# A change to a kernel

A Trainium2 kernel in raw Bass. Each change is traced through the code before it is run; then its result is given, and at the end why.

## The inputs

From the reference program:

~~~python
kernel_name = 'mk_adaln_ffn_d4_seqx_r4_4dc4d3'
~~~

The reference program's inputs, by name, type and shape:

~~~text
x: float32 [32, 64, 1024]
cond_512: float32 [32, 128]
L0_cond_weights: float32 [4, 64, 64, 3]
L0_cond_biases: float32 [4, 64]
L0_cond_mod_w: float32 [4, 64, 128]
L0_cond_mod_b: float32 [4, 64]
L0_ffn_weight: float32 [1024, 1024]
L0_ffn_bias: float32 [1024]
L1_cond_weights: float32 [4, 64, 64, 3]
L1_cond_biases: float32 [4, 64]
L1_cond_mod_w: float32 [4, 64, 128]
L1_cond_mod_b: float32 [4, 64]
L1_ffn_base_w: float32 [1024, 1024]
L1_ffn_base_b: float32 [1024]
L1_ffn_A: float32 [64, 1024]
L1_ffn_B: float32 [16, 1024, 64]
L1_ffn_router_w: float32 [16, 1024]
L2_cond_weights: float32 [4, 64, 64, 3]
L2_cond_biases: float32 [4, 64]
L2_cond_mod_w: float32 [4, 64, 128]
L2_cond_mod_b: float32 [4, 64]
L2_ffn_W_base: float32 [1024, 1024]
L2_ffn_b_base: float32 [1024]
L2_ffn_W_router: float32 [8, 1024]
L2_ffn_b_router: float32 [8]
L2_ffn_lora_A: float32 [8, 1024, 16]
L2_ffn_lora_B: float32 [8, 16, 1024]
L3_cond_weights: float32 [4, 64, 64, 3]
L3_cond_biases: float32 [4, 64]
L3_cond_mod_w: float32 [4, 64, 128]
L3_cond_mod_b: float32 [4, 64]
L3_ffn_U1: float32 [1024, 256]
L3_ffn_V1: float32 [256, 5504]
L3_ffn_U2: float32 [2752, 256]
L3_ffn_V2: float32 [256, 1024]
L3_ffn_b1: float32 [5504]
L3_ffn_b2: float32 [1024]
~~~

## The kernel

This version passes the check below. Parts that the changes do not touch are left out, as marked.

~~~python
import itertools
from contextlib import ExitStack
import numpy as np
import concourse.bass as bass
from concourse import mybir
F32 = mybir.dt.float32
F32R = mybir.dt.float32r
BF16 = mybir.dt.bfloat16
I32 = mybir.dt.int32
U32 = mybir.dt.uint32
ALU = mybir.AluOpType
ACT = mybir.ActivationFunctionType
AX_X = mybir.AxisListType.X
AX_XY = mybir.AxisListType.XY
RED = bass.bass_isa.ReduceOp
DEPTH = 4
P = 128
B = 32
C = 64
L = 1024
NP = B // 2
KB = L // P
HALF = 512
STYLE = 128
NCONV = 4
TAPS = 3
W_SCALE = 1.0 / float(np.sqrt(C * TAPS ** 2))
EPS = 1e-8
FP8_MAX = 448.0
R1, E1 = 64, 16
R2, E2 = 16, 8
RANK, INTER = 256, 2752
NIB = (INTER + P - 1) // P
LAST_I = INTER - (NIB - 1) * P
SMALL = {1: R1 + E1, 2: E2 + E2 * R2}
# ... lines 36 to 41 stand in the diff
        eng.wait_ge(sem, value)
class Steps:
    def __init__(self, sem):
        self.sem, self.n = sem, 0
    def __call__(self, eng, ins):
        self.n += 1
        ins.then_inc(self.sem, 1)
        eng.wait_ge(self.sem, self.n)
def pairs_of(t, h):
    return t.rearrange("p (n two) -> p two n", two=2)[:, h, :]
def outer(t, n):
    return t.unsqueeze(2).broadcast_to([t.shape[0], t.shape[1], n])
def outer2(t, m, n):
    return t.unsqueeze(2).unsqueeze(3).broadcast_to([t.shape[0], t.shape[1], m, n])
def by_planes(t):
    return t.rearrange("p (m s) -> p s m", s=2)
def in_planes(t):
    return t.rearrange("p (s m) -> p s m", s=2)
def over_pairs(eng, iteration):
    iteration(0, True, 3)
    with eng.Fori(1, NP - 3) as p:
        iteration(p, False, 3)
    for ahead in (2, 1, 0):
        iteration(NP - 1 - ahead, False, ahead)
def carry_over(g, dst, src, one):
    for _ in src.shape[2:]:
        one = one.unsqueeze(2)
    return g.tensor_tensor(dst, src, one.broadcast_to(src.shape), ALU.mult)
def take_edges(g, XE, p, row, one):
    planes = in_planes(row)
    carry_over(g, XE[:, bass.ds(p, 1), 0, 2:XW].rearrange("p a (m s) -> p (a s) m", s=2), planes[:, :, 0:4],
               one)
    return carry_over(g, XE[:, bass.ds(p, 1), 2, 0:XW - 2].rearrange("p a (m s) -> p (a s) m", s=2),
                      planes[:, :, HALF - 4:HALF], one)
class Constants:
    def __init__(self, tile):
        self.XE = tile("XE", [P, NP, 3, XW])
# ... lines 79 to 81 left out
        self.s_x, self.s_u, self.s_p, self.s_v = (tile(n, [P, DEPTH, B]) for n in ("s_x", "s_u", "s_p", "s_v"))
        self.a2e, self.be2e, self.a3e, self.be3e, self.dem3e = (
            tile(n, [P, DEPTH, B]) for n in ("a2e", "be2e", "a3e", "be3e", "dem3e"))
        self.in0, self.a1, self.be1 = (tile(n, [P, DEPTH, NP]) for n in ("in0", "a1", "be1"))
        self.edge2 = tile("edge2", [P, DEPTH, B, 2])
        self.Z = tile("Z", [P, DEPTH, TAPS, C])
        self.c_part = [tile("c_hi", [P, CW], F32R), tile("c_lo", [P, CW], F32R)]
        self.xin = tile("xin", [P, 2, HALF])
# ... lines 90 to 99 left out
def program(nc, d, xs):
    with ExitStack() as root:
# ... lines 102 to 107 left out
        ps = root.enter_context(nc.psum_tensor("ps", [P, 8, HALF], F32))
        K = Constants(lambda name, shape, dt=F32: root.enter_context(nc.sbuf_tensor(name, shape, dt)))
        packs = packed(xs[4])
        nbuf = 0
        for layer in range(DEPTH):
            with ExitStack() as keep:
                kept = {}
                def keep_sb(name, shape, dt):
                    kept[name] = keep.enter_context(nc.sbuf_tensor(f"{name}_{layer}", shape, dt))
                if layer == 0:
# ... lines 118 to 122 left out
                    keep_sb("xpl", [P, 2, HALF], F32)
# ... lines 124 to 127 left out
                if layer == 3:
                    keep_sb("pt_hi", [P, 2, B * C], F32R)
                    keep_sb("pt_lo", [P, 2, B * C], F32R)
# ... lines 131 to 143 left out
def prepare(nc, d, x_src, packs, K, kept, sem, steps, ps):
    with ExitStack() as ctx:
        def sb(name, shape, dt=F32):
            return ctx.enter_context(nc.sbuf_tensor("p_" + name, shape, dt))
        style = sb("style", [P, B])
# ... lines 149 to 154 left out
        S = sb("S", [P, DEPTH, NCONV, B])
        S2 = sb("S2", [P, DEPTH, NCONV, B])
        var = sb("var", [P, DEPTH, NCONV, B])
        std = sb("std", [P, DEPTH, NCONV, B])
        dem = sb("dem", [P, DEPTH, NCONV, B])
        tmp = sb("tmp", [P, DEPTH, NCONV, B])
# ... lines 161 to 175 left out
        lo, hi, both = slice(0, C), slice(C, P), slice(0, P)
# ... lines 177 to 180 left out
        def _(sp):
# ... lines 182 to 195 left out
            sp.dma_start(K.XE[:, :, 0, 2:XW], rows[:, :, 0:XW - 2]).then_inc(sem("l0_xe_loaded"), 16)
            sp.dma_start(K.XE[:, :, 2, 0:XW - 2], rows[:, :, L - XW + 2:L]).then_inc(sem("l0_xe_loaded"), 16)
# ... lines 198 to 208 left out
        def _(pe):
            pe.wait_ge(style_loaded, n_style)
            for l in range(DEPTH):
                for i in range(NCONV):
                    k = (l * NCONV + i) * B
                    last = nc.tensor.matmul(ps[:, 5, k:k + B], mod_w[:, l, i, :, :].rearrange("s h c -> s (h c)"),
                                            style[:, :], start=True, stop=True)
            last.then_inc(style_ps, 1)
            pe.wait_ge(c3_ready, 1)
            for l in range(DEPTH):
                for t in range(2):
                    k = (2 * l + t) % 4 * P
                    last = nc.tensor.transpose(ps[:, 7 if l < 2 else 4, k:k + P],
                                               c_full[:, l, C3 + t * P:C3 + (t + 1) * P], K.ident[:, :])
                if l % 2:
                    last.then_inc(c3t_ps, 1)
            pe.wait_ge(demod_in, 1)
            for l in range(DEPTH):
                for i in range(NCONV):
                    k = (l * NCONV + i) * B
                    last = nc.tensor.matmul(ps[:, 6, k:k + B], wsq[:, l, i, :, :].rearrange("p h c -> p (h c)"),
                                            S2[0:C, l, i, :], start=True, stop=True)
            last.then_inc(demod_ps, 1)
        @block.scalar
        def _(act):
# ... lines 234 to 241 left out
            def copy(dst, src):
                return nc.scalar.activation(dst, src, ACT.Copy)
# ... lines 244 to 260 left out
            for h, rows in enumerate((lo, hi)):
                for t in range(TAPS):
                    copy(sec(C1, t, rows, h * C, h * C + C), wT[rows, :, 0, t, :])
            for half in range(2):
                act.wait_ge(c3t_ps, half + 1)
                last = copy(c_full[:, 2 * half:2 * half + 2, CT:CT + 2 * P],
                            ps[:, 4 if half else 7, :].rearrange("p (l c) -> p l c", l=2))
            last.then_inc(act_built, 1)
# ... lines 269 to 273 left out
            nc.scalar.activation(K.c_part[0][:, :], c_full[:, 0, :], ACT.Copy).then_inc(hi0_ready, 1)
        @block.vector
        def _(dve):
            def step(ins):
                steps["dve"](dve, ins)
# ... lines 279 to 284 left out
            step(v.tensor_tensor(S[:, :, :, :].rearrange("p l i b -> p (l i) b"),
                                 ps[:, 5, :].rearrange("p (k b) -> p k b", b=B),
                                 outer(mod_b[:, :, :].rearrange("p l i -> p (l i)"), B), ALU.add))
# ... lines 288 to 297 left out
            def put(dst, *terms):
                if len(terms) == 1:
                    step(v.tensor_copy(dst, terms[0]))
                    return
                step(v.tensor_tensor(dst, terms[0], terms[1], ALU.add))
                for t in terms[2:]:
                    step(v.tensor_tensor(dst, dst, t, ALU.add))
# ... lines 305 to 310 left out
            for tap in range(-1, 2):
                for par in range(2):
                    put(sec(CU, tap + 1, both, par * C, par * C + C), *up(both, upn, par, tap))
                put(sec(UT, 0, lo, (2 - tap) * C, (3 - tap) * C), *up(lo, upt, 0, tap))
                put(sec(UT, 0, hi, (3 - tap) * C, (4 - tap) * C), *up(hi, upt, 1, tap))
# ... lines 316 to 325 left out
            def times_bias(dst, t, i, factor):
                step(v.scalar_tensor_tensor(dst, t, factor, outer(K.cbias[:, :, i], B), ALU.mult, ALU.mult))
# ... lines 328 to 330 left out
            step(v.tensor_tensor(K.s_u[:, :, :], dem[:, :, 0, :], dem[:, :, 1, :], ALU.mult))
# ... lines 332 to 335 left out
            for h in range(2):
                rows = slice(C * h, C * h + C)
                step(v.tensor_copy(K.in0[rows, :, :], halves(S[rows, :, 0, :])[:, :, h, :]))
                step(v.tensor_copy(K.a1[rows, :, :], halves(K.s_u[rows, :, :])[:, :, h, :]))
# ... lines 340 to 348 left out
            v.tensor_tensor(K.c_part[1][:, :], c_full[:, 0, :], K.c_part[0][:, :].bitcast(F32), ALU.subtract)
        @block.gpsimd
        def _(pool):
            def step(ins):
                steps["pool"](pool, ins)
# ... lines 354 to 361 left out
            def copy(dst, src):
                step(g.tensor_copy(dst, src))
            def add(dst, a, b):
                step(g.tensor_tensor(dst, a, b, ALU.add))
# ... lines 366 to 383 left out
def conv_phase(nc, layer, d, x_src, x_dst, pack, K, kept, sem, steps, ps):
    g0 = NP * layer
    n = layer + 1
    r0 = g0 - NP
    lay = f"l{layer}_"
    with_ffn = layer in (1, 2)
    with ExitStack() as ctx:
        def sb(name, shape, dt=F32):
            return ctx.enter_context(nc.sbuf_tensor(lay + name, shape, dt))
        def sb2(name, shape):
            return [sb(name + "_hi", shape, F32R), sb(name + "_lo", shape, F32R)]
        XE, ones, ident, c_part, c_raw, xin, Z = K.XE, K.ones, K.ident, K.c_part, K.c_raw, K.xin, K.Z[:, layer]
        s_x, s_u, s_p, s_v, a2e, be2e, a3e, be3e, dem3e, in0, a1, be1, edge2, cbias = (
            t[:, layer] for t in (K.s_x, K.s_u, K.s_p, K.s_v, K.a2e, K.be2e, K.a3e, K.be3e, K.dem3e, K.in0, K.a1,
                                  K.be1, K.edge2, K.cbias))
        EY = sb("EY", [P, 3, 2, B])
        Xs = sb2("x", [P, 2, HALF + 2])
        Us = sb2("u", [P, 2, HALF + 4])
        Zs = sb2("z", [P, 2, TAPS, C])
        As = sb2("a", [P, 2, 4 * C])
        Gs = sb2("g", [P, 2, HALF])
        if layer == 0:
# ... lines 406 to 409 left out
            qv = sb("qv", [P, HALF])
            qm = sb("qm", [P, HALF])
        else:
            stage = sb("stage", [P, SLOTS, KB * SMALL[2] if layer == 2 else L])
        if with_ffn:
            carrier = sb("carrier", [P, 3])
            bias = sb("bias", [P, L])
            wsp = sb2("w", [P, KB, L])
# ... lines 418 to 420 left out
        if layer == 3:
            u1sp = sb2("u1", [P, KB, RANK])
            pr = sb("pr", [P, RANK])
        if layer == 1:
            iota = sb("iota", [P, E1])
            top = sb("top", [P, 8])
            nmax = sb("nmax", [P, 1])
            ex = sb("ex", [P, E1])
            esum = sb("esum", [P, 1])
            prob = sb("prob", [P, E1])
            index = sb("index", [P, 8], U32)
            indexf = sb("indexf", [P, 2])
            den = sb("den", [P, 2])
            pick = sb("pick", [P, 2])
        if layer == 2:
            rank = sb("rank", [P, E2])
            router_bias = sb("router_bias", [P, E2])
            logit = sb("logit", [P, E2])
            cum = [sb(f"cum{i}", [P, 4 + E2]) for i in range(4)]
            sup = sb("sup", [P, E2])
            tau = sb("tau", [P, 4])
            gate = sb("gate", [P, E2])
            hg = sb("hg", [P, E2, R2])
            gsp = sb2("gt", [P, P])
            bsp = sb2("b", [P, L])
        with ExitStack() as early:
            def sb_early(name, shape, dt=F32):
# ... lines 448 to 467 stand in the diff
            m_dram = d["ffn1_m" if layer == 1 else "ffn2_m"].rearrange("(k p) o -> p k o", p=P)
            chunks.append((m_dram, msp, KB * SMALL[layer]))
            for k in range(KB):
                chunks.append((w_dram[k], [t[:, k, :] for t in wsp], L))
        if layer == 2:
            chunks.append((d["ffn2_b"], [t[:, :] for t in bsp], L))
        if layer == 3:
            u_dram = d["ffn3_u1"].rearrange("(a k p) o -> a p k o", p=P, a=2)
            for a in range(2):
                chunks.append((u_dram[a], [t[:, a * 4:a * 4 + 4, :] for t in u1sp], 4 * RANK))
        counts = (0, KB + 1, KB + 2, 2)
        ch0 = sum(counts[:layer])
        pool0 = sum(min(c, POOL_CHUNKS) for c in counts[:layer])
        w0_dram = d["ffn0_w"].rearrange("(k p) o -> k p o", p=P)
        def staged(k):
            src, dst, width = chunks[k]
            flat = stage[:, k % SLOTS, 0:width]
            if len(dst[0].shape) == 3:
                flat = flat.rearrange("p (k o) -> p k o", k=dst[0].shape[1])
            return flat
        def loads_of(k):
            return sum((c - k % SLOTS + SLOTS - 1) // SLOTS for c in counts[1:layer]) + k // SLOTS + 1
        def wait_lo(eng, k):
            if k < POOL_CHUNKS:
                eng.wait_ge(lo_by_pool, pool0 + k + 1)
            else:
# ... lines 494 to 500 left out
        g_done, gh_ready, gl_ready = sem("g_done"), sem("gh_ready"), sem("gl_ready")
# ... lines 502 to 529 left out
        def _(sp):
# ... lines 531 to 576 left out
            else:
                load_next(1, 2 * g0 + 2)
# ... lines 579 to 586 left out
            def iteration(p, first, ahead):
                if layer == 0:
                    if not first:
                        sp.wait_ge(side[2], p)
                    sp.dma_start(stage[:, 0, 0:HALF],
# ... lines 592 to 594 left out
                if ahead > 1 and layer == 0:
                    spread(p + 2, 2 * (g0 + p) + 4)
                    if ahead > 2:
                        load_natural(p + 3)
                elif ahead > 1:
                    load_next(p + 2, 2 * (g0 + p) + 4)
# ... lines 601 to 606 left out
            if layer == 2:
                sp.wait_ge(xl_ready, 2 * (g0 + NP))
# ... lines 609 to 613 left out
        def _(pe):
            def edges_u():
                pe.wait_ge(xe_ready, n)
                k = 0
                for t in range(TAPS):
                    for ws, ms in PASSES:
                        mm = nc.tensor.matmul(
                            ps[:, 3, 0:NP * 3 * UW].rearrange("p (n k) -> p n k", k=UW),
                            c_part[ws][:, C1 + t * P:C1 + (t + 1) * P],
                            XEs[ms][:, :, :, t:t + UW].rearrange("p n s k -> p (n s) k"),
                            start=(k == 0), stop=(k == 8))
                        k += 1
                mm.then_inc(e0_done, 1)
            def edges_p():
                pe.wait_ge(ue_ready, n)
                for h in range(2):
                    rows = slice(h * C, h * C + C)
                    k = 0
                    for t in range(TAPS):
                        for ws, ms in PASSES:
                            mm = nc.tensor.matmul(
                                ps[:, 5 + h, 0:NP * 3 * PW].rearrange("p (n k) -> p n k", k=PW),
                                c_part[ws][rows, CU + t * P:CU + (t + 1) * P], UEs[ms][rows, :, t:t + PW],
                                start=(k == 0), stop=(k == 8))
                            k += 1
                mm.then_inc(e1_done, 1)
            def edges_v():
                pe.wait_ge(pe_ready, n)
                for h in range(2):
                    k = 0
                    for t in range(2):
                        for ws, ms in PASSES:
                            mm = nc.tensor.matmul(
                                ps[:, 5 + h, 0:NP * 3 * PW].rearrange("p (n k) -> p n k", k=PW),
                                c_part[ws][:, C3 + t * P:C3 + (t + 1) * P],
                                PEs[ms][:, h, :].rearrange("p (n k) -> p n k", k=PW + 1)[:, :, t:t + PW],
                                start=(k == 0), stop=(k == 5))
                            k += 1
                mm.then_inc(e2_done, 1)
            def edges_y():
                pe.wait_ge(ve_ready, n)
                k = 0
                for t in range(4):
                    for ws, ms in PASSES:
                        moving = VEs[ms].rearrange("p (b s k) -> p s k b", s=3, k=9)[:, :, t:t + 3:2, :]
                        mm = nc.tensor.matmul(
                            ps[:, 7, 0:6 * B].rearrange("p (s m b) -> p s m b", s=3, m=2),
                            c_part[ws][:, C4 + t * P:C4 + (t + 1) * P], moving,
                            start=(k == 0), stop=(k == 11))
                        k += 1
                mm.then_inc(e3_done, 1)
            def conv0(p):
                for h in range(2):
                    pe.wait_ge(xl_ready, 2 * (g0 + p) + h + 1)
                    wait_pos(pe, gl_ready if h == 0 else ul_ready, 2 * (g0 + p))
                    k = 0
                    for t in range(2):
                        for ws, ms in PASSES:
                            mm = nc.tensor.matmul(ps[:, h, :], c_part[ws][:, B0 + t * P:B0 + (t + 1) * P],
                                                  Xs[ms][:, h, t:t + HALF], start=(k == 0), stop=(k == 5))
                            k += 1
                    mm.then_inc(c0_done, 1)
            def weights_a(p):
                pe.wait_ge(zl_ready, 2 * (g0 + p) + 2)
                wait_pos(pe, gl_ready, 2 * (g0 + p) - 1)
                k = 0
                for t in range(2):
                    for ws, ms in PASSES:
                        mm = nc.tensor.matmul(
                            ps[:, 2, :].rearrange("p (h k c) -> p h k c", h=2, c=C)[:, :, 1 - t:4 - t, :],
                            c_part[ws][:, CT + t * P:CT + (t + 1) * P], Zs[ms][:, :, :, :],
                            start=(k == 0), stop=(k == 5), skip_group_check=True)
                        k += 1
                mm.then_inc(a_done, 1)
            def weights_g(p):
                for h in range(2):
                    if h == 0:
                        pe.wait_ge(al_ready, 2 * (g0 + p) + 2)
                    else:
# ... lines 693 to 704 stand in the diff
                for h in range(2):
                    pe.wait_ge(gl_ready, 2 * (g0 + p) + h + 1)
                    pe.wait_ge(ul_ready, 2 * (g0 + p) + h + 1)
                    if h == 0:
                        wait_pos(pe, hh_ready, g0 + p)
                        wait_pos(pe, hl_ready, g0 + p)
                    k = 0
                    for q in range(-1, 3):
                        at = (4 - 2 * q) * C
                        for ws, ms in PASSES:
                            mm = nc.tensor.matmul(ps[:, 3 + h, :], Gs[ws][:, h, at:at + P],
                                                  Us[ms][:, h, 1 + q:1 + q + HALF], start=(k == 0), stop=(k == 11))
                            k += 1
                    mm.then_inc(m_done, 1)
            def transpose_h(p):
                for h in range(2):
                    pe.wait_ge(hs_patched, 2 * (g0 + p) + h + 1)
                    for k in range(4):
                        mm = nc.tensor.transpose(ps[:, 3 + h, k * P:(k + 1) * P],
                                                 hs[:, h, k * P:(k + 1) * P], ident[:, :])
                mm.then_inc(t_done, 1)
            def ffn(p):
                pe.wait_ge(hl_ready, g0 + p + 1)
                first = isinstance(p, int) and p == 0
                if with_ffn and not first:
                    pe.wait_ge(small_read, r0 + p)
# ... lines 731 to 735 left out
                for b in range(KB):
                    if first and layer == 3 and b % 4 == 0:
                        wait_lo(pe, b // 4)
                    if layer == 3:
                        for ws, ms in PASSES:
                            mm = nc.tensor.matmul(ps[:, 7, 0:RANK], hsp[ws][:, b, :], u1sp[ms][:, b, :],
                                                  start=(k == 0), stop=(k == 3 * KB - 1))
                            k += 1
                    else:
                        for ws, m in ((0, 2 * SMALL[layer]), (1, SMALL[layer])):
                            mm = nc.tensor.matmul(ps[:, 7, 0:m], hsp[ws][:, b, :], both_m[:, b, 0:m],
                                                  start=(k == 0), stop=(k == 2 * KB - 1), skip_group_check=True)
                            k += 1
                mm.then_inc(small_done, 1)
# ... lines 750 to 754 left out
                for b in range(KB):
# ... lines 756 to 761 left out
                    for ws, ms in PASSES:
                        for o in range(2):
                            mm = nc.tensor.matmul(ps[:, 5 + o, :], hsp[ws][:, b, :],
                                                  wsp[ms][:, b, o * HALF:(o + 1) * HALF],
                                                  start=(k == 0), stop=(layer == 1 and k == 3 * KB - 1))
                        k += 1
                if layer == 2:
# ... lines 769 to 771 left out
                    for k, (ws, ms) in enumerate(PASSES):
                        for o in range(2):
                            mm = nc.tensor.matmul(ps[:, 5 + o, :], gsp[ws][:, :],
                                                  bsp[ms][:, o * HALF:(o + 1) * HALF],
                                                  start=False, stop=(k == 2))
                mm.then_inc(ffn_done, 1)
            def transpose_p(p):
                pe.wait_ge(side[0], side0[0] + p + 1)
                for r in range(2):
                    mm = nc.tensor.transpose(ps[:, 7, (2 + r) * P:(3 + r) * P], pr[:, r * P:(r + 1) * P], ident[:, :])
                mm.then_inc(side[1], 1)
# ... lines 783 to 815 left out
            if layer == 3:
                transpose_p(NP - 1)
        @block.scalar
        def _(act):
            def column(t, p, h):
                return t[:, bass.ds(2 * p + h, 1)]
            def split_x(p):
                act.wait_ge(x_loaded, x0 + x_dmas * (p + 1))
                wait_pos(act, c0_done, 2 * (g0 + p))
                for h in range(2):
                    nc.scalar.activation(Xs[0][:, h, 1:HALF + 1], xin[:, h, :], ACT.Copy,
                                         scale=column(s_x, p, h)).then_inc(xh_ready, 1)
            def split_z(p):
                wait_pos(act, a_done, g0 + p)
                for h in range(2):
                    nc.scalar.activation(Zs[0][:, h, :, :], Z[:, :, :], ACT.Copy,
                                         scale=column(s_v, p, h)).then_inc(zh_ready, 1)
            def read_a(p):
                act.wait_ge(a_done, g0 + p + 1)
                for h in range(2):
                    nc.scalar.activation(As[0][:, h, :], ps[:, 2, h * 4 * C:(h + 1) * 4 * C], ACT.Copy,
                                         scale=column(s_p, p, h)).then_inc(ah_ready, 1)
            def read_u(p):
                for h in range(2):
                    act.wait_ge(c0_done, 2 * (g0 + p) + h + 1)
                    nc.scalar.activation(Us[0][:, h, 1:HALF + 1], ps[:, h, :], ACT.Copy).then_inc(uh_ready, 1)
# ... lines 842 to 849 stand in the diff
                    nc.scalar.activation(hs[:, h, :], ps[:, 3 + h, :], ACT.Identity,
                                         bias=EY[:, 1, 0, bass.ds(h * NP + p, 1)],
                                         scale=dem3e[:, bass.ds(h * NP + p, 1)]).then_inc(hs_ready, 1)
            def split_h(p):
                act.wait_ge(t_done, g0 + p + 1)
                if layer > 0:
                    dst = hsp[0][:, :, :]
                else:
                    dst = kept["H_all"][:, bass.ds(p, 1), :].rearrange("p a (k t) -> p (a k) t", k=KB)
                nc.scalar.activation(dst.rearrange("p k (h c) -> p h k c", h=2),
                                     ps[:, 3:5, :].rearrange("p h (k c) -> p h k c", c=C),
                                     ACT.Copy).then_inc(hh_ready, 1)
            def chunk(k):
                act.wait_ge(chunk_loaded[k % SLOTS], 16 * loads_of(k))
                nc.scalar.activation(chunks[k][1][0], staged(k), ACT.Copy).then_inc(chunk_hi, 1)
            def tail(p):
                if layer == 1:
                    act.wait_ge(side[0], side0[0] + p + 1)
                    nc.scalar.activation(ex[:, :], small[:, R1:R1 + E1], ACT.Exp, bias=nmax[:, :],
                                         accum_out=esum[:, :]).then_inc(side[1], 1)
                if layer == 2:
                    act.wait_ge(side[1], side0[1] + p + 1)
                    nc.scalar.activation(gsp[0][:, :], ps[:, 7, 3 * P:4 * P], ACT.Copy).then_inc(side[2], 1)
                if layer == 3:
                    act.wait_ge(small_done, r0 + p + 1)
                    nc.scalar.activation(pr[:, :], ps[:, 7, 0:RANK], ACT.Copy).then_inc(side[0], 1)
            def tail_p(p):
                act.wait_ge(side[1], side0[1] + p + 1)
                nc.scalar.activation(kept["pt_hi"][:, :, bass.ds(p * P, P)],
                                     ps[:, 7, 2 * P:4 * P].rearrange("p (r t) -> p r t", r=2),
                                     ACT.Copy).then_inc(side[2], 1)
            def next_weights():
                act.wait_ge(c_loaded, 16 * (layer + 1))
                act.wait_ge(g_done, 2 * (g0 + NP))
                nc.scalar.activation(c_part[0][:, :], c_raw[:, :], ACT.Copy).then_inc(chi_ready, 1)
# ... lines 885 to 896 left out
            def quantise(i):
                act.wait_ge(half_loaded, 16 * (i + 1))
                act.wait_ge(side[3], i + 1)
                nc.scalar.activation(qv[:, :], stage[:, 0, 0:HALF], ACT.Copy, scale=wr[:, :]).then_inc(side[2], 1)
# ... lines 901 to 946 left out
        def _(dve):
            def step(ins):
                steps["dve"](dve, ins)
            v = nc.vector
            lo, hi = slice(0, C), slice(C, P)
            def column(t, p, h):
                return t[:, bass.ds(2 * p + h, 1)]
            def split_x(p):
                for h in range(2):
                    dve.wait_ge(xh_ready, 2 * (g0 + p) + h + 1)
                    v.scalar_tensor_tensor(Xs[1][:, h, 1:HALF + 1], xin[:, h, :], column(s_x, p, h),
                                           Xs[0][:, h, 1:HALF + 1].bitcast(F32), ALU.mult,
                                           ALU.subtract).then_inc(xl_ready, 1)
            def split_z(p):
                for h in range(2):
                    dve.wait_ge(zh_ready, 2 * (g0 + p) + h + 1)
                    v.scalar_tensor_tensor(Zs[1][:, h, :, :].rearrange("p k c -> p (k c)"),
                                           Z[:, :, :].rearrange("p k c -> p (k c)"), column(s_v, p, h),
                                           Zs[0][:, h, :, :].rearrange("p k c -> p (k c)").bitcast(F32), ALU.mult,
                                           ALU.subtract).then_inc(zl_ready, 1)
            def read_a(p):
                dve.wait_ge(ah_ready, 2 * (g0 + p) + 2)
                for h in range(2):
                    v.scalar_tensor_tensor(As[1][:, h, :], ps[:, 2, h * 4 * C:(h + 1) * 4 * C], column(s_p, p, h),
                                           As[0][:, h, :].bitcast(F32), ALU.mult, ALU.subtract).then_inc(al_ready, 1)
            def read_u(p):
                for h in range(2):
                    dve.wait_ge(uh_ready, 2 * (g0 + p) + h + 1)
                    v.tensor_tensor(Us[1][:, h, 1:HALF + 1], ps[:, h, :], Us[0][:, h, 1:HALF + 1].bitcast(F32),
# ... lines 976 to 984 stand in the diff
                    parts = [hsp[i][:, :, :].rearrange("p k (h c) -> p k h c", h=2) for i in range(2)]
                    v.tensor_tensor(parts[1], ps[:, 3:5, :].rearrange("p h (k c) -> p k h c", c=C),
                                    parts[0].bitcast(F32), ALU.subtract).then_inc(hl_ready, 1)
                else:
                    dve.wait_ge(hs_patched, 2 * (g0 + p) + 2)
                    v.tensor_reduce(kept["hmax"][:, bass.ds(p, 1)], hs[:, :, :], AX_XY, ALU.max,
                                    apply_absolute_value=True).then_inc(hl_ready, 1)
            def next_weights():
                dve.wait_ge(chi_ready, layer + 1)
                v.tensor_tensor(c_part[1][:, :], c_raw[:, :], c_part[0][:, :].bitcast(F32),
                                ALU.subtract).then_inc(clo_ready, 1)
            todo = iter(range(POOL_CHUNKS, len(chunks)))
            def some_chunks(count):
                for k in itertools.islice(todo, count):
                    dve.wait_ge(chunk_hi, ch0 + k + 1)
                    v.tensor_tensor(chunks[k][1][1], staged(k), chunks[k][1][0].bitcast(F32),
                                    ALU.subtract).then_inc(lo_by_dve, 1)
            def parts_of(f, t, out):
                step(v.tensor_copy(t[0], f))
                v.tensor_tensor(t[1], f, t[0].bitcast(F32), ALU.subtract).then_inc(out, 1)
            def edges_x():
                if layer == 0:
                    dve.wait_ge(xe_loaded, 32)
                step(v.tensor_tensor(xe_f[:, :, :, :].rearrange("p n s k -> p n (s k)"),
                                     XE[:, :, :, :].rearrange("p n s k -> p n (s k)"), outer(in0, 3 * XW), ALU.mult))
                parts_of(xe_f[:, :, :, :], [t[:, :, :, :] for t in XEs], xe_ready)
            def edges_u():
                dve.wait_ge(e0_done, n)
                step(v.tensor_tensor(ue_f[:, :, :], ps[:, 3, 0:NP * 3 * UW].rearrange("p (n k) -> p n k", n=NP),
                                     outer(a1, 3 * UW), ALU.mult))
                step(v.tensor_tensor(ue_f[:, :, :], ue_f[:, :, :], outer(be1, 3 * UW), ALU.add))
                step(v.memset(ue_f[:, :, 0:3 * UW:3 * UW - 1], 0.0))
                parts_of(ue_f[:, :, :].rearrange("p n (s k) -> p (n s) k", s=3), [t[:, :, :] for t in UEs], ue_ready)
            def edges_p():
                dve.wait_ge(e1_done, n)
                for rows, at in ((lo, 0), (hi, 1)):
                    for h in range(2):
                        own = slice(h * NP, (h + 1) * NP)
                        f = pe_f[rows, h * 3 * NP:(h + 1) * 3 * NP, at:at + PW]
# ... lines 1024 to 1028 left out
                step(v.tensor_tensor(windows[lo, :, 0, 0], windows[lo, :, 0, 0], edge2[lo, :, 0], ALU.subtract))
                step(v.tensor_tensor(windows[hi, :, 2, PW], windows[hi, :, 2, PW], edge2[hi, :, 1], ALU.subtract))
# ... lines 1031 to 1033 left out
            def edges_v():
# ... lines 1035 to 1041 left out
                parts_of(ve_f[:, :, :].rearrange("p b k -> p (b k)"), VEs, ve_ready)
            def edges_y():
                dve.wait_ge(e3_done, n)
                flat = EY[:, :, :, :].rearrange("p s m b -> p (s m) b")
                step(v.tensor_tensor(flat, ps[:, 7, 0:6 * B].rearrange("p (k b) -> p k b", k=6),
                                     dem3e.unsqueeze(1).broadcast_to([P, 6, B]), ALU.mult))
# ... lines 1048 to 1062 left out
            def tail(p):
# ... lines 1064 to 1095 left out
                if layer == 2:
# ... lines 1097 to 1117 left out
                    link(14, v.tensor_scalar(gate[:, :], logit[:, :], tau[:, 3:4], 0.0,
                                             ALU.subtract, ALU.max))
# ... lines 1120 to 1123 left out
                    v.tensor_tensor(gsp[1][:, :], ps[:, 7, 3 * P:4 * P], gsp[0][:, :].bitcast(F32),
                                    ALU.subtract).then_inc(side[3], 1)
# ... lines 1126 to 1132 left out
            def tail_p(p):
                dve.wait_ge(side[2], side0[2] + p + 1)
                cols = bass.ds(p * P, P)
                v.tensor_tensor(kept["pt_lo"][:, :, cols],
                                ps[:, 7, 2 * P:4 * P].rearrange("p (r t) -> p r t", r=2),
                                kept["pt_hi"][:, :, cols].bitcast(F32), ALU.subtract).then_inc(side[3], 1)
# ... lines 1139 to 1143 left out
            def quantise(i):
# ... lines 1145 to 1153 left out
                dst = kept["wq"][:, :, :].rearrange("p k (o m) -> p (k o) m", o=2)[:, bass.ds(i, 1), :]
                v.tensor_tensor(dst.rearrange("p a m -> p (a m)"), qv[:, :], qm[:, :],
                                ALU.subtract).then_inc(side[3], 1)
# ... lines 1157 to 1186 left out
                    read_a(p + 1)
                    split_x(p + 1)
                if ahead > 1:
                    split_z(p + 2)
                if layer == 3:
                    tail_p(p - 1)
                if layer == 0:
                    quantise(p - 1)
                if ahead:
                    read_u(p + 1)
                split_h(p)
                if ahead:
                    read_g(p + 1)
                elif with_ffn:
                    next_weights()
                if layer > 0:
                    tail(p)
            over_pairs(dve, iteration)
            if layer == 0:
                quantise(NP - 1)
            if layer == 3:
                tail_p(NP - 1)
        @block.gpsimd
        def _(pool):
            def step(ins):
                steps["pool"](pool, ins)
# ... lines 1213 to 1218 stand in the diff
                if t is Us[1]:
                    last.then_inc(zeros_ready, 1)
                    pool.wait_ge(zeros_ready, 2 * layer + 1)
                else:
                    step(last)
            step(g.memset(pe_f[:, :, :], 0.0))
            step(g.memset(ve_f[:, :, :], 0.0))
            g.memset(EY[:, :, :, :], 0.0).then_inc(zeros_ready, 1)
            if layer == 0:
                def planes(p):
                    pool.wait_ge(xnat_loaded, 16 * (p + 1))
                    wait_pos(pool, x_loaded, x_dmas * p)
                    carry_over(g, xpl[:, :, :], by_planes(xnat[:, :]), ones[:, :]).then_inc(xpl_ready, 1)
                planes(1)
            def chunk(k):
                pool.wait_ge(chunk_hi, ch0 + k + 1)
                g.tensor_tensor(chunks[k][1][1], staged(k), chunks[k][1][0].bitcast(F32),
                                ALU.subtract).then_inc(lo_by_pool, 1)
            if with_ffn:
                pool.wait_ge(bias_loaded, 16 * n)
                step(g.tensor_copy(in_planes(bias[:, :]), by_planes(bias_n[:, :])))
            for k in range(min(POOL_CHUNKS, len(chunks))):
                chunk(k)
            pool.wait_ge(ey_ready, n)
            def patch(p):
                for h in range(2):
                    pool.wait_ge(hs_ready, 2 * (g0 + p) + h + 1)
                    carry_over(g, hs[:, h, :].rearrange("p (a b) -> p a b", b=2)[:, 0:HALF // 2:HALF // 2 - 1, :],
# ... lines 1247 to 1262 left out
def fp8_ffn(nc, d, x_src, x_dst, K, kept, sem, steps, ps):
    H_all, wq, hmax, w_inv = (kept[n] for n in ("H_all", "wq", "hmax", "w_inv"))
    with ExitStack() as ctx:
# ... lines 1266 to 1331 left out
        def _(act):
            act.wait_ge(sem("c_loaded"), 16)
            nc.scalar.activation(K.c_part[0][:, :], K.c_raw[:, :], ACT.Copy).then_inc(sem("chi_ready"), 1)
            act.wait_ge(inv_ready, 1)
            def body(p, s, first):
                if not first:
                    act.wait_ge(quant_ready, p - 1)
                nc.scalar.activation(value[:, s, :].unsqueeze(1), H_all[:, bass.ds(p, 1), :], ACT.Copy,
                                     scale=inv[:, 1:2]).then_inc(value_ready, 1)
            turns(act, body)
        @block.vector
        def _(dve):
# ... lines 1344 to 1346 left out
            v.tensor_tensor(K.c_part[1][:, :], K.c_raw[:, :], K.c_part[0][:, :].bitcast(F32),
                            ALU.subtract).then_inc(sem("clo_ready"), 1)
# ... lines 1349 to 1353 left out
            def quantise(p, s, first):
# ... lines 1355 to 1365 left out
                v.tensor_tensor(quant[:, s, :, :].rearrange("p k t -> p (k t)"), value[:, s, :],
                                magic[:, s, :], ALU.subtract).then_inc(quant_ready, 1)
# ... lines 1368 to 1391 left out
        def _(pe):
            def body(p, s, first):
# ... lines 1394 to 1396 left out
                for k in range(KB):
                    for o in range(2):
                        mm = nc.tensor.matmul(ps[:, 2 * s + o, :], quant[:, s, k, :],
                                              wq[:, k, o * HALF:(o + 1) * HALF],
                                              start=(k == 0), stop=(k == KB - 1))
                mm.then_inc(mm_done, 1)
            turns(pe, body)
def expert_delta(nc, d, x_src, x_dst, K, kept, sem, steps, ps):
    comb, res = kept["comb"], kept["res"]
    with ExitStack() as ctx:
# ... lines 1407 to 1416 left out
        (b_hi, b_lo, g_ready, t_done, gh_ready, gl_ready, mm_done, xo_ready, edges_taken) = (
            sem("e_" + s) for s in ("b_hi", "b_lo", "g_ready", "t_done", "gh_ready", "gl_ready",
# ... lines 1419 to 1446 left out
        def _(pe):
            def transposes(p, s, first):
                pe.wait_ge(g_ready, p + 1)
                if not (isinstance(p, int) and p == 0):
                    pe.wait_ge(gl_ready, p)
# ... lines 1452 to 1456 left out
            def product(p, s, first):
                pe.wait_ge(gl_ready, p + 1)
# ... lines 1459 to 1461 left out
                for k in range(KB):
                    for ws, ms in PASSES:
                        for o in range(2):
                            mm = nc.tensor.matmul(ps[:, 2 + 2 * s + o, :], gsp[ws][:, s, k, :],
                                                  bsp[ms][:, k, o * HALF:(o + 1) * HALF],
                                                  start=(n == 0), stop=(n == 3 * KB - 1))
                        n += 1
                mm.then_inc(mm_done, 1)
# ... lines 1470 to 1484 left out
        def _(act):
            def hi(p, s, first):
# ... lines 1487 to 1489 left out
                nc.scalar.activation(gsp[0][:, s, :, :], ps[:, 0:2, :].rearrange("p c (k t) -> p (c k) t", t=P),
                                     ACT.Copy).then_inc(gh_ready, 1)
            hi(0, 0, True)
            for k in range(KB):
                act.wait_ge(loaded[k % 2], 16 * (k // 2 + 1))
                nc.scalar.activation(bsp[0][:, k, :], stage[:, k % 2, :], ACT.Copy).then_inc(b_hi, 1)
# ... lines 1496 to 1500 left out
        def _(dve):
# ... lines 1502 to 1508 left out
            def lo(p, s):
                dve.wait_ge(gh_ready, p + 1)
                v.tensor_tensor(gsp[1][:, s, :, :], ps[:, 0:2, :].rearrange("p c (k t) -> p (c k) t", t=P),
                                gsp[0][:, s, :, :].bitcast(F32), ALU.subtract).then_inc(gl_ready, 1)
# ... lines 1513 to 1525 left out
            for k in range(KB):
                dve.wait_ge(b_hi, k + 1)
                v.tensor_tensor(bsp[1][:, k, :], stage[:, k % 2, :], bsp[0][:, k, :].bitcast(F32),
                                ALU.subtract).then_inc(b_lo, 1)
# ... lines 1530 to 1554 left out
def gated_ffn(nc, d, x_src, x_dst, kept, sem, steps, ps):
    pt = [kept["pt_hi"], kept["pt_lo"]]
    T = B * C // 2
    NT = T // P
    with ExitStack() as ctx:
# ... lines 1560 to 1570 left out
        gate = sb("gate", [P, 2, HALF])
        prod = sb("prod", [P, 2, HALF])
        asp = [sb("a_hi", [P, 2, HALF], F32R), sb("a_lo", [P, 2, HALF], F32R)]
# ... lines 1574 to 1629 left out
        def _(pe):
            for half in range(2):
                def gate_up(n, s, g, short):
# ... lines 1633 to 1637 left out
                    cols = slice(half * T + g * HALF, half * T + (g + 1) * HALF)
                    for gu in range(2):
                        k = 0
                        for r in range(2):
                            for ws, ms in PASSES:
                                mm = nc.tensor.matmul(ps[0:m, 2 * g + gu, :], v1sp[ws][:, s, r, gu, 0:m],
                                                      pt[ms][:, r, cols], start=(k == 0), stop=(k == 5))
                                k += 1
                    mm.then_inc(gu_done, 1)
                def project(i, n, s, g, short):
# ... lines 1648 to 1652 left out
                    for r in range(2):
                        for k, (ws, ms) in enumerate(PASSES):
                            mm = nc.tensor.matmul(ps[:, 4 + 2 * g + r, :],
                                                  u2sp[ws][0:m, s, r * P:(r + 1) * P],
                                                  asp[ms][0:m, g, :], start=(start and k == 0),
                                                  stop=(short and k == 2))
                    mm.then_inc(z_done, 1)
# ... lines 1660 to 1674 left out
                for t in range(NT):
# ... lines 1676 to 1679 left out
                    for r in range(2):
                        for ws, ms in PASSES:
                            for o in range(2):
                                mm = nc.tensor.matmul(ps[:, 2 * s + o, :], zsp[ws][:, r, t * P:(t + 1) * P],
                                                      v2sp[ms][:, r, o * HALF:(o + 1) * HALF],
                                                      start=(k == 0), stop=(k == 5))
                            k += 1
                    mm.then_inc(o_done, 1)
        @block.scalar
        def _(act):
            def split_v1(n, s, short):
# ... lines 1691 to 1694 left out
                nc.scalar.activation(v1sp[0][:, s, :, :, 0:m].rearrange("p r g i -> p (r g) i"),
                                     v1[:, s, :, :, 0:m].rearrange("p r g i -> p (r g) i"),
                                     ACT.Copy).then_inc(w_hi, 1)
            def split_u2(n, s, short):
# ... lines 1699 to 1701 left out
                nc.scalar.activation(u2sp[0][0:m, s, :], u2[0:m, s, :], ACT.Copy).then_inc(w_hi, 1)
# ... lines 1703 to 1706 left out
            def act_hi(n, g, m):
# ... lines 1708 to 1710 left out
                nc.scalar.activation(asp[0][0:m, g, :], prod[0:m, g, :], ACT.Copy).then_inc(ah_ready, 1)
            act.wait_ge(const_loaded, 48)
            nc.scalar.activation(v2sp[0][:, :, :], v2[:, :, :], ACT.Copy).then_inc(v2_hi, 1)
            for half in range(2):
# ... lines 1715 to 1728 left out
                for g in range(2):
# ... lines 1730 to 1732 left out
                    nc.scalar.activation(zsp[0][:, :, g * HALF:(g + 1) * HALF], ps[:, 4 + 2 * g:6 + 2 * g, :],
                                         ACT.Copy).then_inc(zh_ready, 1)
        @block.vector
        def _(dve):
            v = nc.vector
            dve.wait_ge(v2_hi, 1)
            v.tensor_tensor(v2sp[1][:, :, :], v2[:, :, :], v2sp[0][:, :, :].bitcast(F32),
                            ALU.subtract).then_inc(v2_lo, 1)
            def split_v1(n, s, short):
                m = rows_of(short)
                dve.wait_ge(w_hi, 2 * n + 1)
                v.tensor_tensor(v1sp[1][:, s, :, :, 0:m].rearrange("p r g i -> p (r g) i"),
                                v1[:, s, :, :, 0:m].rearrange("p r g i -> p (r g) i"),
                                v1sp[0][:, s, :, :, 0:m].rearrange("p r g i -> p (r g) i").bitcast(F32),
                                ALU.subtract).then_inc(w_lo, 1)
            def split_u2(n, s, short):
                m = rows_of(short)
                dve.wait_ge(w_hi, 2 * n + 2)
                v.tensor_tensor(u2sp[1][0:m, s, :], u2[0:m, s, :], u2sp[0][0:m, s, :].bitcast(F32),
                                ALU.subtract).then_inc(w_lo, 1)
# ... lines 1753 to 1758 left out
            for half in range(2):
# ... lines 1760 to 1771 left out
                for g in range(2):
                    dve.wait_ge(zh_ready, 2 * half + g + 1)
                    v.tensor_tensor(zsp[1][:, :, g * HALF:(g + 1) * HALF], ps[:, 4 + 2 * g:6 + 2 * g, :],
                                    zsp[0][:, :, g * HALF:(g + 1) * HALF].bitcast(F32),
                                    ALU.subtract).then_inc(zl_ready, 1)
# ... lines 1777 to 1787 left out
        def _(pool):
# ... lines 1789 to 1791 left out
            for half in range(2):
                def body(i, n, s, first, short):
                    m = rows_of(short)
                    for g in range(2):
                        pool.wait_ge(ah_ready, 2 * n + g + 1)
                        nc.gpsimd.tensor_tensor(asp[1][0:m, g, :], prod[0:m, g, :],
                                                asp[0][0:m, g, :].bitcast(F32),
                                                ALU.subtract).then_inc(al_ready, 1)
# ... lines 1800 to 1804 left out
def layouts(x):
    def f(a):
        return np.ascontiguousarray(a)
    out = {"x": f(x["x"].reshape(B * C, L)), "style": f(x["cond_512"].T), "ident": np.eye(P, dtype=np.float32),
# ... lines 1809 to 1820 left out
    out["ffn0_w_halves"] = f(w0.reshape(KB, P, 2, HALF).transpose(0, 2, 1, 3).reshape(2 * KB * P, HALF))
# ... lines 1822 to 1840 left out
def kernel(**inputs):
# ... lines 1842 to 1850 left out
    for i in range(n_buf - 1):
        xs.append(nc.dram_tensor(f"x_{i + 1}", (B * C, L), F32, kind="Internal").ap())
    xs.append(nc.dram_tensor("out", (B * C, L), F32, kind="ExternalOutput").ap())
    program(nc, d, xs)
    r = run_bass_kernel_spmd(nc, [arrays], core_ids=[0])
    return r.results[0]["out"].reshape(B, C, L)
~~~

## The check

Each version is built for the chip and then run in the instruction-level simulator with its race detector on. The run must end, and the outputs must be finite and agree with the reference within bounds. A version can fail by a data race, a semaphore race, a deadlock, NaN or inf, wrong values, a read of memory that it has not written, or a refusal by the build. The simulator fills memory that was never written with NaN and refuses most reads of bytes that still belong to an earlier tile.

## Change 1, to the kernel above

~~~diff
--- before.py
+++ after.py
@@ -36,6 +36,7 @@
 PASSES = ((0, 0), (0, 1), (1, 0))
 B0, C1, CU, C3, C4, UT, CT = 0, 2 * P, 5 * P, 8 * P, 10 * P, 14 * P, 17 * P
 CW = 19 * P
+TAPS7 = 7 * C
 XW, UW, PW = 10, 8, 6
 def wait_pos(eng, sem, value):
     if not isinstance(value, int) or value > 0:
@@ -448,20 +449,24 @@
                 return early.enter_context(nc.sbuf_tensor(lay + name, shape, dt))
             def sb2_early(name, shape):
                 return [sb_early(name + "_hi", shape, F32R), sb_early(name + "_lo", shape, F32R)]
+            XEs = sb2_early("xe", [P, NP, 3, XW])
+            UEs = sb2_early("ue", [P, NP * 3, UW])
             xe_f = sb_early("xe_f", [P, NP, 3, XW])
             ue_f = sb_early("ue_f", [P, NP, 3 * UW])
             pe_f = sb_early("pe_f", [P, B * 3, PW + 1])
             ve_f = sb_early("ve_f", [P, B, 27])
             bias_n = sb_early("bias_n", [P, L]) if with_ffn else None
-            XEs = sb2_early("xe", [P, NP, 3, XW])
-            UEs = sb2_early("ue", [P, NP * 3, UW])
             PEs = sb2_early("pe", [P, 2, NP * 3 * (PW + 1)])
-        VEs = [t[:, :, :].rearrange("p h m -> p (h m)")[:, 0:B * 27] for t in Gs]
         hs = sb("hs", [P, 2, HALF])
         if layer > 0:
             hsp = sb2("h", [P, KB, P])
+            VEs = [t[:, :, :].rearrange("p k m -> p (k m)")[:, 0:B * 27] for t in hsp]
+        else:
+            VEs = [t[:, :] for t in sb2("ve", [P, B * 27])]
         if with_ffn:
             xr = sb("xr", [P, L])
+        def tap_rooms(part, h):
+            return Gs[part][0:C, h, C:HALF], Gs[part][C:P, h, 0:TAPS7]
         chunks = []
         if with_ffn:
             w_dram = d["ffn1_w" if layer == 1 else "ffn2_w"].rearrange("(k p) o -> k p o", p=P)
@@ -693,12 +698,11 @@
                         pe.wait_ge(ul_ready, 2 * (g0 + p) + 1)
                     bank = 2 if h == 0 else 0
                     k = 0
-                    for e in range(-2, 3):
-                        at = (2 - e) * C
+                    for b in range(4):
                         for ws, ms in PASSES:
-                            mm = nc.tensor.matmul(ps[:, bank, at:at + 4 * C],
-                                                  c_part[ws][:, UT + at:UT + at + P], As[ms][:, h, :],
-                                                  start=(k == 0), stop=(k == 14), skip_group_check=True)
+                            mm = nc.tensor.matmul(ps[0:C, bank, b * C:(b + 4) * C],
+                                                  c_part[ws][:, UT + (b + 1) * C:UT + (b + 2) * C], As[ms][:, h, :],
+                                                  start=(k == 0), stop=(k == 11), skip_group_check=True)
                             k += 1
                     mm.then_inc(g_done, 1)
             def main(p):
@@ -842,8 +846,9 @@
             def read_g(p):
                 for h in range(2):
                     act.wait_ge(g_done, 2 * (g0 + p) + h + 1)
-                    nc.scalar.activation(Gs[0][:, h, :], ps[:, 2 if h == 0 else 0, :], ACT.Copy,
-                                         scale=column(s_u, p, h)).then_inc(gh_ready, 1)
+                    for dst in tap_rooms(0, h):
+                        nc.scalar.activation(dst, ps[0:C, 2 if h == 0 else 0, 0:TAPS7], ACT.Copy,
+                                             scale=column(s_u, p, h)[0:C]).then_inc(gh_ready, 1)
             def read_h(p):
                 for h in range(2):
                     act.wait_ge(m_done, 2 * (g0 + p) + h + 1)
@@ -976,9 +981,12 @@
                                     ALU.subtract).then_inc(ul_ready, 1)
             def read_g(p):
                 for h in range(2):
-                    dve.wait_ge(gh_ready, 2 * (g0 + p) + h + 1)
-                    v.scalar_tensor_tensor(Gs[1][:, h, :], ps[:, 2 if h == 0 else 0, :], column(s_u, p, h),
-                                           Gs[0][:, h, :].bitcast(F32), ALU.mult, ALU.subtract).then_inc(gl_ready, 1)
+                    dve.wait_ge(gh_ready, 4 * (g0 + p) + 2 * h + 2)
+                    for dst in tap_rooms(1, h):
+                        last = v.scalar_tensor_tensor(dst, ps[0:C, 2 if h == 0 else 0, 0:TAPS7],
+                                                      column(s_u, p, h)[0:C], tap_rooms(0, h)[0].bitcast(F32),
+                                                      ALU.mult, ALU.subtract)
+                    last.then_inc(gl_ready, 1)
             def split_h(p):
                 dve.wait_ge(hh_ready, g0 + p + 1)
                 if layer > 0:
@@ -1213,6 +1221,9 @@
             g = nc.gpsimd
             for t in Xs:
                 step(g.memset(t[:, :, 0:HALF + 2:HALF + 1].bitcast(F32), 0.0))
+            for t in Gs:
+                step(g.memset(t[0:C, :, 0:C].bitcast(F32), 0.0))
+                step(g.memset(t[C:P, :, TAPS7:HALF].bitcast(F32), 0.0))
             for t in Us:
                 step(g.memset(t[:, :, 0:1].bitcast(F32), 0.0))
                 last = g.memset(t[:, :, HALF + 1:HALF + 4].bitcast(F32), 0.0)
~~~

### Trace

1. Hunks in order.
 - `TAPS7` = 448 is added.
 - `XEs` and `UEs` move to the front of the `early` allocations. `VEs` leaves `Gs` for `hsp` (layers 1 to 3) or for new `ve` tiles (layer 0). `tap_rooms` is new.
 - `weights_g` goes from 15 matmuls of 128 rows to 12 of 64 rows, in banks 2 and 0.
 - ACT `read_g` writes two rooms per half, each with an increment of `gh_ready`.
 - DVE `read_g` waits for a new count and issues two subtractions, with one increment of `gl_ready`.
 - Pool gains four memsets on `Gs`.

2. Is the algebra kept? In `put(sec(UT, 0, lo, (2 - tap) * C, ...))`, the low rows fill UT blocks 3, 2, 1. The high rows, at `(3 - tap) * C`, fill blocks 4, 3, 2. The other blocks serve as zeros in the old scheme.
 The old matmul at `at = b*C` gave block b to output rows 0-63 and block b+1 to rows 64-127. So the lower rows held sums of blocks 1..4 at columns 1C..4C, and the upper rows held the same sums shifted left by one C.
 The new loop puts block b+1 at columns b*C..(b+4)*C, for b = 0..3. That is the upper form, 448 columns wide. `tap_rooms` places it at `C:HALF` (512-64 = 448) in the low partitions and at `0:448` in the high ones. Both match the old contents.

3. PSUM bits. At b=0, k=0 `start` clears the bank over quadrants 0 and 1 and writes columns 0-255. The other two passes add. At b=1 columns 64-255 add, while 256-319 have a clear bit and overwrite, after which its next passes add. b=3 covers 192-447. The last k is 11, equal to `stop=(k == 11)`. The readers take `0:TAPS7`, all of it written. Rows 64-127 of the bank are left stale but no longer read, and `conv0` and `weights_a` start their own groups over all 128 rows. The weights' last slice ends at UT+5C, inside the 6C section. A 64-row fp32r product already occurs in `gate_up`, where `LAST_I` = 2752-2688 = 64.

4. Operands of the readers. ACT reads PSUM partitions 0-63 with `scale=column(s_u, p, h)[0:C]` and writes partitions 0-63, then 64-127. Both starts are quadrant starts and the counts are 64. DVE has one PSUM tensor, one SBUF tensor starting at partition 0 and a pointer scalar at partition 0. The vector-engine page's hang rule concerns two SBUF tensor inputs in different quadrants, and here there is only one. The output is in SBUF.

5. Are the scales of rows 64-127 equal to those of rows 0-63? The old upper half used `s_u[64:128]`. `mod_w` is flattened as `"s h c -> s (h c)"` with 64 channels, and `wsq` likewise. In `prepare`, `K.a1[rows]` takes `s_u[rows]` for batch half h, while `CU` is built over `both` rows from `up(both, upn, par, tap)`. The edge path therefore treats both halves as the same channels for different samples, which needs duplicated values. The loader lines are left out, but this printed use fixes the meaning. The high part subtracted for the upper room is the lower room's, and the same rounding of the same product gives the same bits.

6. Counts. `gh_ready` gains 4 per pair. At layer 0, p=0, h=0 DVE waits for 2, and for h=1 it waits for 4. At p=7 the waits are 30 and 32. At layer 3, p=15, g0+p = 63, so they are 254 and 256, the last equal to the total of 4*64. `gl_ready` still gains 2 per pair, so `conv0` (2(g0+p)), `weights_a` (2(g0+p)-1) and `main` keep their counts. No other printed line of the conv phase waits on `gh_ready`; `expert_delta` uses its own names with `e_`.

7. Is the first DVE subtraction covered by the increment on the second? The PSUM page gives VectorE a strict FIFO queue, and the vector-engine page says the next op does not start until the pipe empties. The two do not depend on each other: they write disjoint partitions and read ACT data covered by the wait. An increment on completion of the second follows completion of the first. That closes PE's read of both rooms and the reuse of banks 2 and 0.

8. Bank sharing. DVE for h=0 waits for both ACT reads of bank 2, and ACT may then be in bank 0. For h=1 DVE waits for count 4 before touching bank 0. `weights_g` into bank 2 follows `al_ready`, and into bank 0 it follows `ul_ready`. No pair is newly exposed.

9. Who writes the zero columns of `Gs` before `main` reads them? `main` takes `at` = 6C, 4C, 2C, 0 with width 2C, so all 512 columns. Low 0:64 and high 448:512 come from the Pool memsets, through `bitcast(F32)` as with `Xs`. They run in `step` before the `Us` memsets and before `then_inc(zeros_ready, 1)`, so whatever orders the `Us` pads for PE orders these too; the consuming wait is left out. The old `VEs` inside `Gs` would have soiled these columns, hence the move. ACT and DVE write only the complementary rooms.

10. Do the new `VEs` overlap live early tiles? Bytes from the early base, new order: XEs 0-3840, UEs 3840-6912, xe_f to 8832, ue_f to 10368, pe_f to 13056, ve_f to 16512, bias_n to 20608 if present, then PEs (5376 bytes). After release: hs 0-4096, hsp hi 4096-8192, hsp lo 8192-12288, xr 12288-16384. VEs hi is 4096-7552 and VEs lo 8192-11648. They touch UEs, xe_f, ue_f and part of pe_f, but neither ve_f, the source of `parts_of`, nor PEs. Without the move of XEs and UEs, ve_f would lie at 6144-9600 and be overwritten by its own split.
 `edges_v` on DVE follows `edges_p`, and PE's reads of UEs finish before `e1_done`, which precedes `pe_ready`. So the overlapped tiles are dead.

11. Layer 0: hs 0-4096, ve hi 4096-7552, ve lo 7552-11008, again below ve_f at 13056. These 11008 bytes fit inside the early peak of 21888, so the peak does not grow.

12. Is `hsp` overwritten while `edges_y` still reads it? `split_h(0)` waits for `t_done`, which follows `hs_patched`, then `hs_ready`. Pool's patching also follows `ey_ready`, which follows `e3_done`. All 864 columns of VEs are written by the full split before PE reads them.

13. `xr` now overlays pe_f's tail and ve_f; before, it overlaid bias_n's tail and part of XEs. Could its first load land before `edges_v` is done? The load lines in the SP block are left out, so its gate cannot be checked. No printed line shows a fault.

14. Weighing: no printed line gives a fault. The riskiest new access is DVE's write of VEs into `hsp` over early tiles, closed by the byte map of step 10 and by the `e1_done`/`pe_ready` chain. The remaining doubt is the unseen gate of `xr`, which would show as a race. The forecast is a pass.

Verdict before the run: it passes the check (chance of passing: 81 in 100).

### Result

The version passed the check. It also gave the right result on a Trainium2 chip.

## Why change 1 passed

A near version failed with a data race:

~~~text
PsumBankConflict: PSUM bank conflict (core 0): DVE READ(ps) and the earlier Activation READ(ps) both use PSUM bank 2, partitions 0-31, and nothing orders them: the earlier instruction is Activation instruction #53 and engine DVE is only synchronized with Activation instructions through #52.
Prior Instruction I-991 : ACT Activation out=[dt.float32r@l0_g_hi_set+65536:[[1024, 64], [1, 448]]] in=[dt.float32@ps_set+1024:[[4096, 64], [1, 448]], 0, dt.float32@s_u_set:[[128, 64], [1, 1]], 0] func=ActivationFunctionType.Copy  update:S[gh_ready]++1
[cut]
~~~

From that version to this one:

~~~diff
--- before.py
+++ after.py
@@ -982,6 +982,6 @@
             def read_g(p):
                 for h in range(2):
-                    for i, dst in enumerate(tap_rooms(1, h)):
-                        dve.wait_ge(gh_ready, 4 * (g0 + p) + 2 * h + i + 1)
+                    dve.wait_ge(gh_ready, 4 * (g0 + p) + 2 * h + 2)
+                    for dst in tap_rooms(1, h):
                         last = v.scalar_tensor_tensor(dst, ps[0:C, 2 if h == 0 else 0, 0:TAPS7],
                                                       column(s_u, p, h)[0:C], tap_rooms(0, h)[0].bitcast(F32),
~~~

The easiest place to break is DVE `read_g`. For each half, ACT now reads the same columns of one bank twice, once per room, incrementing `gh_ready` each time. DVE then reads that bank twice too. `dve.wait_ge(gh_ready, 4 * (g0 + p) + 2 * h + 2)` stands before the room loop, so both ACT reads are complete before DVE's first read: 2 for the first half of the first pair, 4 for the second.

The near version waited inside the loop for `4 * (g0 + p) + 2 * h + i + 1`. With i = 0 that is 1, met by the first ACT copy alone. The message names the other copy, #53. Its output at `+65536` with row step 1024 is partition 64, the second room of half 0. Its input at `+1024` is bank 2. DVE was ordered only through #52, so the two reads could meet in the bank.

The deciding rule is on the PSUM page: two engines must not access one bank and quadrant together, reads against reads included. The message agrees. Half 1 uses bank 0, so ACT may run ahead there while DVE reads bank 2. `weights_g` overwrites 64 rows only, and the rooms take just those rows.

The trace in hindsight. Step 8 decided it: DVE "waits for both ACT reads of bank 2"; step 6's counts (2, 4, 30, 32, 254, 256) recount correctly.

Step 7 leans on "the next op does not start until the pipe empties". The same page adds that an op which is not held starts earlier. Here the second room's output starts in quadrant 2 and the previous SBUF output started in quadrant 0, so that op is held; but the order does not need this, since VectorE's strict FIFO queue, which step 7 also cites, carries it.

Steps 5, 9 and 13 rested on left-out lines: the style loader, the wait on `zeros_ready` and the load gate of `xr`. The pass shows no fault from them in the simulator, and the chip result was right. Step 10's byte map recounts correctly.

To carry over. When one PSUM read by ACT is split into several in one bank and quadrant, each with its own increment, check that another engine's first read of that bank and quadrant after them waits for the last of them, even though both sides only read.
